# A change to a kernel

A Trainium2 kernel in Tile. Each change is traced through the code before it is run; then its result is given, and at the end why.

## The inputs

The reference program's inputs, by name, type and shape:

~~~text
x: float32 [4, 256, 64, 64]
L0_conv_smooth_w: float32 [256, 256, 3, 3]
L0_conv_smooth_b: float32 [256]
L0_conv_gn1_w: float32 [256]
L0_conv_gn1_b: float32 [256]
L0_conv_g_w: float32 [128, 256]
L0_conv_g_b: float32 [128]
L0_conv_theta_w: float32 [128, 256]
L0_conv_theta_b: float32 [128]
L0_conv_phi_w: float32 [128, 256]
L0_conv_phi_b: float32 [128]
L0_conv_w_w: float32 [256, 128]
L0_conv_w_b: float32 [256]
L0_conv_gn2_w: float32 [256]
L0_conv_gn2_b: float32 [256]
L1_conv_g_norm: float32 [1, 256, 1, 1]
L1_conv_w_qkv: float32 [384, 256]
L1_conv_w_out: float32 [256, 128]
L1_conv_b_out: float32 [256]
L1_conv_g_out: float32 [1, 256, 1, 1]
L2_conv_Wd1: float32 [8, 256]
L2_conv_bd1: float32 [8]
L2_conv_Wd2: float32 [2304, 8]
L2_conv_bd2: float32 [2304]
L2_conv_Wp1: float32 [8, 256]
L2_conv_bp1: float32 [8]
L2_conv_Wp2: float32 [65536, 8]
L2_conv_bp2: float32 [65536]
L2_conv_bias: float32 [256]
L3_conv_experts: float32 [4, 256, 256, 1, 1]
L3_conv_w1: float32 [64, 256]
L3_conv_w2: float32 [4, 64]
~~~

## The kernel

This version passes the check below. Parts that the changes do not touch are left out, as marked.

~~~python
from contextlib import ExitStack
import concourse.bass as bass
import concourse.tile as tile
from concourse import mybir
from concourse.masks import make_identity
from concourse._compat import with_exitstack
F32 = mybir.dt.float32
AF = mybir.ActivationFunctionType
ALU = mybir.AluOpType
AX = mybir.AxisListType
P = 128
NH = 2
HW = 64
N = HW * HW
CH = 1024
RB = 8
HEADS, HD = 4, 32
HID = HEADS * HD
R = 8
NE = 4
EH = 64
NQ = N // 512
GUARD_MAX, NORM2_MAX = (1e28, 1e25), 3600.0
# ... lines 24 to 37 stand in the diff
            for n in part:
                credit += n * self.rate
# ... lines 40 to 50 stand in the diff
    nc = tc.nc
    B = x.shape[0]
    cp = ctx.enter_context(tc.tile_pool(name="const", bufs=1))
    wk = ctx.enter_context(tc.tile_pool(name="work", bufs=1))
    sp = ctx.enter_context(tc.tile_pool(name="small", bufs=2))
    pp = ctx.enter_context(tc.tile_pool(name="ps", bufs=1, space=bass.MemoryType.PSUM))
    def k4(name):
        return wk.tile([P, CH], F32, tag="k4", name=name, bufs=10)
    pool4 = k4
    def k2(name):
        return wk.tile([P, 512], F32, tag="k2", name=name, bufs=6)
    def junk():
        return wk.tile([P, 512], F32, tag="junk", name="junk")
    def bank(name):
        return pp.tile([P, 512], F32, tag="bank", name=name, bufs=8)
    def tt(o, a, b, op):
        nc.vector.tensor_tensor(o, a, b, op)
    def stt(o, a, s, b, op0, op1):
        nc.vector.scalar_tensor_tensor(o, a, s, b, op0, op1)
    def add_by_dma(o, i):
        nc.gpsimd.dma_start(out=o, in_=i, accum_op=ALU.add)
    xp = cp.tile([P, NH, HW + 2, HW], F32, name="xp")
    big = cp.tile([P, NH, N], F32, name="big")
    tpg = cp.tile([P, 3, N], F32, name="tpg")
    ra = cp.tile([P, NH, IY, HW + 2], F32, name="ra")
# ... lines 76 to 82 stand in the diff
    nc.gpsimd.memset(ra[:, :, :, HW + 1:HW + 2], 0.0)
    def load_x(b):
        for h in range(NH):
            for q in range(2):
                rows = bass.ts(q, HW // 2)
                nc.sync.dma_start(out=xin[:, h, rows, :],
                                  in_=x[b, bass.ts(h, P), bass.ts(q, N // 2)].rearrange("p (y x) -> p y x", x=HW))
    load_x(0)
    def resident(name, src):
        t = cp.tile(list(src.shape), F32, name=name)
        nc.sync.dma_start(out=t, in_=src)
        return t
    bigf = big.rearrange("p h n -> p (h n)")
# ... lines 96 to 121 left out
    def block_average(name, k):
        member = sp.tile([P, P // k], F32, name=name + "_m", bufs=1)
# ... lines 124 to 136 left out
    ps = bank("ps_wn")
# ... lines 138 to 141 left out
    wmax = sp.tile([P, 1], F32, name="wmax", bufs=1)
    nc.vector.tensor_reduce(wmax, ps[:, 0:2 * HID], AX.X, ALU.max)
    for side in range(2):
        nc.vector.tensor_scalar(guard[:, side, B * NQ:B * NQ + 1], wmax, GUARD_MAX[side] / NORM2_MAX, None, ALU.mult)
    filters = tc.dram_tile([TY, NH, P, TX, NH, P], F32, name="filters")
    def transform_filter():
        taps = wc_s.rearrange("p h (i j) o -> p h i j o", i=3)
        across = bigf[:, NW:NW + 2 * NH * 3 * NH * P].rearrange("p (k h i o) -> p k h i o", k=2, h=NH, i=3)
        s = rt.rearrange("p h y x -> p (h y x)")[:, 0:NH * 3 * NH * P].rearrange("p (h i o) -> p h i o", h=NH, i=3)
        u = tpg.rearrange("p k n -> p (k n)").rearrange("p (a b h o) -> p a b h o", a=TY, b=TX, h=NH)
        for h in range(NH):
            tt(s[:, h], taps[:, h, :, 0], taps[:, h, :, 2], ALU.add)
            tt(across[:, 0, h], s[:, h], taps[:, h, :, 1], ALU.add)
            tt(across[:, 1, h], s[:, h], taps[:, h, :, 1], ALU.subtract)
        for b in range(TX):
            f = 0.5 if b in (1, 2) else 1.0
            w = [across[:, b - 1, :, i, :] if b in (1, 2) else taps[:, :, i, 0 if b == 0 else 2] for i in range(3)]
# ... lines 159 to 175 left out
    def stats_tile():
        return sp.tile([P, NH, 8, 6], F32, name="st")
    def group_finish(st, avg, eps, shift=None):
        mv = sp.tile([P, NH, 2], F32, name="mv")
        for h in range(NH):
            nc.vector.bn_aggr(mv[:, h, :], st[:, h, :, :].rearrange("p c s -> p (c s)"))
        if shift is not None:
            tt(mv[:, :, 0], mv[:, :, 0], shift, ALU.add)
        yield 1
        pm = bank("pm")
# ... lines 186 to 193 left out
        pv = bank("pv")
        nc.tensor.matmul(pv[:, 0:NH], avg, ev, start=True, stop=True)
        rstd = sp.tile([P, NH], F32, name="rstd")
# ... lines 197 to 199 left out
    def norm_bias(gm, rstd, shift):
        nb = sp.tile([P, NH], F32, name="nb")
        tt(nb, shift, gm, ALU.subtract)
        tt(nb, nb, rstd, ALU.mult)
        return nb
    def affine(gm, rstd, gw, gb, before, factor):
        sc = sp.tile([P, NH], F32, name="sc")
        sh = sp.tile([P, NH], F32, name="sh")
        tt(sc, rstd, gw, ALU.mult)
        tt(sh, before, gm, ALU.subtract)
        tt(sh, sh, sc, ALU.mult)
        tt(sh, sh, gb, ALU.add)
        if factor != 1.0:
            nc.vector.tensor_scalar(sc, sc, factor, None, ALU.mult)
            nc.vector.tensor_scalar(sh, sh, factor, None, ALU.mult)
        return sc, sh
    def negated(gm, rstd):
        nb = sp.tile([P, NH], F32, name="nb")
        stt(nb, gm, -1.0, rstd, ALU.mult, ALU.mult)
        return nb
    xs_d = tc.dram_tile([B, NH, P, N], F32, name="xs_d")
    wy_d = tc.dram_tile([B, NH, P, N], F32, name="wy_d")
    image = big.rearrange("p h (i k x) -> p h i k x", k=MY, x=HW)
    def rows_of(k, h=None):
        sel = slice(k, k + MY * (IY - 1) + 1, MY)
        return xp[:, :, sel, :] if h is None else xp[:, h, sel, :]
    def down(a):
        A, T = ra[:, :, :, 1:HW + 1], rt
        mul, add, sub = ALU.mult, ALU.add, ALU.subtract
# ... lines 229 to 239 left out
    def across(k):
        def col(j):
            return ra[:, :, :, j:j + MX * (IX - 1) + 1:MX]
        v = k4("v")
# ... lines 244 to 246 left out
    def convolve(w, b):
        st = stats_tile()
        for h in range(NH):
            for c in range(8):
                nc.vector.bn_stats(st[:, h, c, :], xin[:, h, bass.ts(c, RB), :].rearrange("p y x -> p (y x)"))
                yield 0.3
        _, gm, rstd = yield from group_finish(st, avg8, 1e-5)
        nb = negated(gm, rstd)
        for q in range(4):
            rows = bass.ts(q, HW // 4)
            nc.vector.tensor_scalar(xin[:, 0, rows, :], xin[:, 0, rows, :], gm[:, 0:1], rstd[:, 0:1],
                                    ALU.subtract, ALU.mult)
            nc.scalar.activation(xin[:, 1, rows, :], xin[:, 1, rows, :], AF.Identity,
                                 bias=nb[:, 1:2], scale=rstd[:, 1:2])
            yield 0.5
        st = stats_tile()
        def stats(k):
            for oh in range(NH):
                for s in range(2):
                    nc.vector.bn_stats(st[:, oh, 2 * k + s, :], image[:, oh, bass.ts(s, IY // 2), k, :])
        PRODUCTS = [(a, k) for a in range(TY) for k in (1, 2, 0, 3)]
        def load_filters(i):
            res = []
            for oh in range(NH):
                u = wk.tile([P, NH, P], F32, tag="u", name="u", bufs=4)
                nc.sync.dma_start(out=u, in_=filters[PRODUCTS[i][0], oh, :, PRODUCTS[i][1]])
                res.append(u)
            return res
        us = load_filters(0)
        for h in range(NH):
            nc.sync.dma_start(out=xs_d[b, h], in_=x[b, bass.ts(h, P), :])
        dst, one = [None] * NH, [None] * NH
        def products(a, k, v, u):
            ps = [bank("ps_conv") for _ in range(NH)]
            for oh in range(NH):
                for h in range(NH):
                    nc.tensor.matmul(ps[oh], u[oh][:, h, :], v[:, bass.ts(h, 512)], start=(h == 0), stop=(h == NH - 1))
                if k == 1:
                    one[oh] = k2("one").rearrange("p (y x) -> p y x", x=IX)
                    nc.scalar.copy(one[oh], ps[oh].rearrange("p (y x) -> p y x", x=IX))
            if k != 1:
                w.later(1, lambda: joined(a, k, ps))
        def joined(a, k, ps):
            for oh in range(NH):
                p = ps[oh].rearrange("p (y x) -> p y x", x=IX)
                if k == 2:
                    dst[oh] = image[:, oh, :, a, :] if a in (0, 1, 3) else k4("t").rearrange("p (y x) -> p y x", x=HW)
                even, odd = dst[oh][:, :, 0::2], dst[oh][:, :, 1::2]
# ... lines 295 to 297 left out
                elif k == 0:
# ... lines 299 to 301 left out
            if k == 3:
                for oh in range(NH):
                    w.later(1, lambda oh=oh, t=dst[oh]: rows_joined(a, oh, t))
                if a == 4:
                    for j in range(3):
                        w.later(2 + j, lambda j=j: stats(j))
        def rows_joined(a, oh, t):
            y0, y1, y2, y3 = (image[:, oh, :, j, :] for j in range(MY))
            if a == 2:
                tt(y2, y1, t, ALU.add)
                tt(y1, y1, t, ALU.subtract)
                tt(y0, y0, y2, ALU.add)
            elif a == 4:
                both = k4("both").rearrange("p (y x) -> p y x", x=HW)
                tt(both, y3, t, ALU.add)
                tt(y3, y3, t, ALU.subtract)
                tt(y0, y0, both, ALU.add)
# ... lines 319 to 321 left out
            elif a == 5:
                tt(y3, y3, t, ALU.add)
        for i, (a, k) in enumerate(PRODUCTS):
# ... lines 325 to 331 left out
            w.later(1, lambda a=a, k=k, v=v, u=u: products(a, k, v, u))
            yield 0.9
        yield from w.pending()
        stats(3)
        bias = vec_s[:, V_SB, :]
        _, gm, rstd = yield from group_finish(st, avg32, 1e-5, bias)
        sc, sh = affine(gm, rstd, vec_s[:, V_G1W, :], vec_s[:, V_G1B, :], bias, 1.0)
        for c in range(N // CH):
            cols = bass.ts(c, CH)
            for h in range(NH):
                nc.scalar.activation(big[:, h, cols], big[:, h, cols], AF.Relu, bias=sh[:, h:h + 1], scale=sc[:, h:h + 1])
                w.later(1, lambda h=h, cols=cols: add_by_dma(xs_d[b, h, :, cols], big[:, h, cols]))
                yield 0.3
    def project():
        for c in range(N // 512):
            cols = bass.ts(c, 512)
            for k in (1, 0):
                ps = bank("ps_tp")
                for h in range(NH):
                    nc.tensor.matmul(ps, wtpg_s[:, h, k, :], big[:, h, cols], start=(h == 0), stop=(h == NH - 1))
                nc.scalar.activation(tpg[:, k, cols], ps, AF.Identity, bias=btp_s[:, k:k + 1])
            ps = bank("ps_g").rearrange("p (j o) -> p j o", o=P)
            for j in range(4):
                for h in range(NH):
                    nc.tensor.matmul(ps[:, j, :], big[:, h, bass.ts(4 * c + j, P)], wtpg_s[:, h, 2, :],
# ... lines 357 to 359 left out
    NM = N // CH * 4
    wy_stats = {}
    def attend(b):
        probs, todo = {}, []
        st = wy_stats[b] = sp.tile([P, NH, 8, 6], F32, name="wy_st")
        def logits(i):
            q, m = divmod(i, NM)
            pr = k4("pr")
            for s in range(2):
                pf = bank("pf")
# ... lines 370 to 372 left out
        def ended(q, py, tot):
            at = b * NQ + q
            inv = wk.tile([P, 512], F32, tag="inv", name="inv")
            nc.vector.scalar_tensor_tensor(inv, tot[:, 0:512], 1.0, tot[:, 512:CH], ALU.mult, ALU.add,
                                           accum_out=guard[:, 0, at:at + 1])
            yield
            pss = bank("pss")
# ... lines 380 to 385 left out
            nc.scalar.activation(junk(), inv, AF.Copy, accum_out=guard[:, 1, at:at + 1])
            wt = k4("wt").rearrange("p (h n) -> p h n", h=NH)
            for h in range(NH):
                ps = bank("ps_wy")
                nc.tensor.matmul(ps, ww_s[:, bass.ts(h, P)], yt, start=True, stop=True)
                nc.scalar.copy(wt[:, h, :], ps)
            yield
            for h in range(NH):
                nc.vector.bn_stats(st[:, h, q, :], wt[:, h, :])
            nc.sync.dma_start(out=wy_d[b].rearrange("h p n -> p h n")[:, :, bass.ts(q, 512)], in_=wt)
        logits(0)
        for i in range(NQ * NM):
            q, m = divmod(i, NM)
            if m == 0:
                py = bank("py")
                tot = k4("tot")
# ... lines 402 to 405 left out
                                 start=(m == 0 and s == 0), stop=(m == NM - 1 and s == 1))
            if m == 1:
                tt(tot, probs[i - 1], probs[i], ALU.add)
            elif m > 1:
                tt(tot, tot, probs[i], ALU.add)
            for t in todo:
                next(t, None)
            if m == NM - 1:
                todo = [ended(q, py, tot)]
                next(todo[0])
            yield i + 1 < NQ * NM
# ... lines 417 to 447 stand in the diff
        NC = N // 512
        def normed(c):
            cols = bass.ts(c, 512)
            xg = k4("xg").rearrange("p (h n) -> p h n", h=NH)
            for h in range(NH):
                nc.scalar.activation(xg[:, h, :], big[:, h, cols], AF.Identity, bias=nb[:, h:h + 1], scale=rstd[:, h:h + 1])
            sq = k4("sq").rearrange("p (h n) -> p h n", h=NH)
            nc.scalar.activation(sq, xg, AF.Square)
            s2 = k2("s2")
            tt(s2, sq[:, 0, :], sq[:, 1, :], ALU.add)
            return xg, s2
        def norms(s2):
            ps = bank("ps_ss")
            for j in range(4):
                nc.tensor.matmul(ps[:, j:j + 1], s2[:, bass.ts(j, P)], ones[:, 0:1], start=True, stop=True)
            rinv = sp.tile([P, 4], F32, name="rinv", bufs=4)
# ... lines 464 to 466 left out
        def qkv(xg, rinv):
            qk = k4("qk").rearrange("p (j o) -> p j o", j=4)
            v1 = k4("v1")[:, 0:4 * (P + 1)].rearrange("p (j o) -> p j o", j=4)
            nc.gpsimd.memset(v1[:, :, P:P + 1], 1.0)
            for j in range(4):
                ps = bank("ps_qkv")
# ... lines 473 to 475 left out
                nc.scalar.activation(qk[:, j, :], ps[:, 0:2 * HID], AF.Exp, scale=rinv[:, j:j + 1])
                nc.scalar.activation(v1[:, j, 0:P], ps[:, 2 * HID:3 * HID], AF.Copy, scale=rinv[:, j:j + 1])
                yield 0.125
            q = qk[:, :, 0:HID].rearrange("p j (g d) -> p j g d", d=HD)
            qs = sp.tile([P, 4, HEADS], F32, name="qs", bufs=3)
# ... lines 481 to 484 left out
        def context(c, qk, v1):
            pt = bank("ps_qt")
            for j in range(4):
                nc.tensor.transpose(pt[:, bass.ts(j, P)], qk[:, j, 0:HID], ident)
            nc.scalar.copy(qT[:, bass.ts(c, 512)], pt)
# ... lines 490 to 492 left out
        ahead = normed(0)
        yield 1
        ready = ahead[0], norms(ahead[1])
        last = None
        for c in range(NC):
            if c + 1 < NC:
                ahead = normed(c + 1)
            yield 0.5
            if last is not None:
                context(c - 1, *last)
            last = yield from qkv(*ready)
            if c + 1 < NC:
                ready = ahead[0], norms(ahead[1])
        yield 1
        context(NC - 1, *last)
# ... lines 508 to 512 left out
        pt = bank("ps_cm")
        nc.tensor.transpose(pt[:, 0:P], cm, ident)
        cmT = k2("cmT")[:, 0:P]
        nc.scalar.copy(cmT, pt[:, 0:P])
        yield 1
        pw = bank("ps_w2")
# ... lines 519 to 522 left out
        st = stats_tile()
        def outputs(c):
            zr = sp.tile([P, 4], F32, name="zr", bufs=3)
            banks = []
            for s in range(2):
                ps = bank("ps_o").rearrange("p (j o) -> p j o", j=2)
                for j in range(2):
                    nc.tensor.matmul(ps[:, j, :], qT[:, bass.ts(4 * c + 2 * s + j, P)], w2, start=True, stop=True)
                for j in range(2):
                    nc.scalar.activation(junk()[:, 0:NH * P], ps[:, j, :], AF.Square, accum_out=zr[:, 2 * s + j:2 * s + j + 1])
                banks.append(ps)
            nc.vector.tensor_scalar(zr, zr, 1e-24, None, ALU.max)
            rsqrt(zr, zr)
            return zr, banks
# ... lines 537 to 542 stand in the diff
            cols = bass.ts(c, 512)
            for h in range(NH):
                pt = bank("ps_zt")
                for j in range(4):
                    nc.tensor.transpose(pt[:, bass.ts(j, P)], z[:, j, bass.ts(h, P)], ident)
                stt(big[:, h, cols], pt, gains[:, 1, h:h + 1], big[:, h, cols], ALU.mult, ALU.add)
                nc.vector.bn_stats(st[:, h, c, :], big[:, h, cols])
        last = None
        for c in range(NC):
            zb = outputs(c)
            yield 0.6
            if last is not None:
                added(c - 1, last)
            last = scaled(*zb)
            yield 0.6
        yield 1
        added(NC - 1, last)
        return st
    TAPS = [(i, j) for i in range(3) for j in range(3) if (i, j) != (1, 1)]
    def generated(w, b, big, k4, st, sh, diag):
        _, gm, rstd = yield from group_finish(st, avg8, 1e-5, sh)
        nb = norm_bias(gm, rstd, sh)
        off = sp.tile([P, NH], F32, name="off")
        tt(off, gm, sh, ALU.subtract)
# ... lines 567 to 569 left out
        pb1 = bank("ps_b1")
        for h in range(NH):
            nc.tensor.matmul(pb1[0:2 * R, 0:1], w1n[:, h, :], off[:, h:h + 1], start=(h == 0), stop=(h == NH - 1))
        b1n = sp.tile([2 * R, 1], F32, name="b1n")
        tt(b1n, b1_s, pb1[0:2 * R, 0:1], ALU.subtract)
        hs = sp.tile([2 * R, 8], F32, name="hs")
        pk = k2("pk")
        nc.sync.dma_start(out=pk, in_=bp2)
        def load_wp2(j):
            t = pool4("wp2").rearrange("p (r o) -> p r o", r=2)
            nc.sync.dma_start(out=t, in_=wp2[:, bass.ts(j, 2), :])
            return t
        for c in range(N // 512):
            ps = bank("ps_h")
            for h in range(NH):
                nc.tensor.matmul(ps[0:2 * R, :], w1n[:, h, :], big[:, h, bass.ts(c, 512)],
# ... lines 586 to 593 stand in the diff
        pd = sp.tile([2 * R, 2 * R], F32, name="pd")
        nc.vector.tensor_scalar(pd, ident[0:2 * R, 0:2 * R], pooled, 1.0 / N, ALU.mult, ALU.mult)
        yield 1
        ppl = bank("ps_pool")
        nc.tensor.matmul(ppl[:, 0:2 * R], ones[0:2 * R, :], pd, start=True, stop=True)
        pb = sp.tile([P, 2 * R], F32, name="pb")
        nc.vector.tensor_copy(pb, ppl[:, 0:2 * R])
        dkp = k2("dkp")[:, 0:NH * 9 * R].rearrange("p (k r) -> p k r", r=R)
        tt(dkp, wd2_s, pb[:, 0:R].unsqueeze(1).to_broadcast([P, NH * 9, R]), ALU.mult)
        dk = sp.tile([P, NH * 9], F32, name="dk")
        nc.vector.tensor_reduce(dk, dkp, AX.X, ALU.add)
        tt(dk, dk, bd2_s, ALU.add)
        st = stats_tile()
        rows = CH // HW
        PARTS = [(c, h) for c in range(N // CH) for h in range(NH)]
        def centre(i):
            c, h = PARTS[i]
            t = k4("dw")
            k = h * 9 + 4
            nc.scalar.activation(t.rearrange("p (y x) -> p y x", x=HW), xin[:, h, bass.ts(c, rows), :], AF.Copy, scale=dk[:, k:k + 1])
            return t
        def pointwise(c, s, dw):
            res = []
            for oh in range(NH):
                ps = bank("ps_pw")
                for h in range(NH):
                    nc.tensor.matmul(ps, pk[:, h * NH * P + oh * P:h * NH * P + (oh + 1) * P], dw[h][:, bass.ts(s, 512)],
                                     start=(h == 0), stop=(h == NH - 1))
                res.append(ps)
            w.later(1, lambda: pointwise_added(2 * c + s, res))
        def pointwise_added(c, res):
            cols = bass.ts(c, 512)
            for oh in range(NH):
                tt(big[:, oh, cols], res[oh], big[:, oh, cols], ALU.add)
                nc.vector.bn_stats(st[:, oh, c, :], big[:, oh, cols])
        def taps(i):
            c, h = PARTS[i]
            dst = dw[i].rearrange("p (y x) -> p y x", x=HW)
            for ty, tx in TAPS:
                dx = tx - 1
                x0, x1 = max(0, -dx), min(HW, HW - dx)
                k = h * 9 + 3 * ty + tx
# ... lines 636 to 655 stand in the diff
        dw = {mine[0]: centre(mine[0])}
        slices = [load_wp2(0), load_wp2(1)]
# ... lines 658 to 666 stand in the diff
                    if j % 2 == 1 and j // 2 + 2 < R // 2:
                        slices.append(load_wp2(j // 2 + 2))
# ... lines 669 to 674 stand in the diff
        yield 2
        yield from w.pending()
# ... lines 677 to 687 stand in the diff
        pool = sp.tile([P, NH], F32, name="rpool")
        tt(pool, mv[:, :, 0], gm, ALU.subtract)
        tt(pool, pool, rstd, ALU.mult)
        yield 1
        ph = bank("ps_hid")
        for h in range(NH):
            nc.tensor.matmul(ph[0:EH, 0:1], rw1_s[:, h, :], pool[:, h:h + 1], start=(h == 0), stop=(h == NH - 1))
        hid = sp.tile([EH, 1], F32, name="hid")
        nc.vector.tensor_scalar(hid, ph[0:EH, 0:1], 0.0, None, ALU.max)
        hb = k2("hb")[0:EH, 0:P]
        nc.vector.tensor_scalar(hb, ones[0:EH, :], hid, None, ALU.mult)
        yield 1
        pl = bank("ps_log")
        nc.tensor.matmul(pl[:, 0:NE], hb, rw2_s, start=True, stop=True)
        nm = sp.tile([P, 1], F32, name="lnm")
        nc.vector.tensor_reduce(nm, pl[:, 0:NE], AX.X, ALU.max, negate=True)
        al = sp.tile([P, NE], F32, name="al")
        asum = sp.tile([P, 1], F32, name="asum")
        nc.scalar.activation(al, pl[:, 0:NE], AF.Exp, bias=nm, accum_out=asum)
        nc.vector.reciprocal(asum, asum)
        nc.vector.tensor_scalar(al, al, asum, None, ALU.mult)
        wm = k2("wm")
        for j in range(NE):
            if j == 0:
                nc.vector.tensor_scalar(wm, ex[j // 2][:, j % 2, :], al[:, 0:1], None, ALU.mult)
# ... lines 713 to 747 stand in the diff
            for part in parts:
                yield from part(w)
# ... lines 750 to 755 stand in the diff
        count = iter(range(1 << 20))
        def take(name):
            i = next(count)
            return pool(name) if i % 2 else spare[i // 2 % len(spare)]
        return take
    transform_filter()
    run(Chain(lambda w: convolve(w, 0)).steps())
    run(project())
    E = mybir.EngineType
    with tc.manual_schedule(engines={E.PE, E.Activation, E.DVE, E.Pool, E.SP}):
        for b in range(B - 1):
            attention = attend(b)
# ... lines 768 to 784 stand in the diff
    nc = tc.nc
    B = x.shape[0]
    cp = ctx.enter_context(tc.tile_pool(name="const", bufs=1))
    slots = ctx.enter_context(tc.tile_pool(name="slots", bufs=9))
    tp = ctx.enter_context(tc.tile_pool(name="trans", bufs=2))
    sp = ctx.enter_context(tc.tile_pool(name="small", bufs=3))
    psf = ctx.enter_context(tc.tile_pool(name="psf", bufs=2, space=bass.MemoryType.PSUM))
    pst = ctx.enter_context(tc.tile_pool(name="pst", bufs=2, space=bass.MemoryType.PSUM))
    psa = ctx.enter_context(tc.tile_pool(name="psa", bufs=2, space=bass.MemoryType.PSUM))
    def slot(name):
        return slots.tile([P, N], F32, tag="slot", name=name)
    def wide(name):
        return psf.tile([P, CH], F32, tag="wide", name=name)
    def bank(name):
        return pst.tile([P, 512], F32, tag="bank", name=name)
    def acc(name):
        return psa.tile([P, 512], F32, tag="acc", name=name)
    def load_x(b):
        halves = []
        for h in range(NH):
            t = slot(f"x_{b}_{h}")
            for q in range(2):
                cols = bass.ts(q, N // 2)
                nc.sync.dma_start(out=t[:, cols], in_=x[b, h * P:(h + 1) * P, cols])
            halves.append(t)
# ... lines 810 to 853 left out
    def group_stats(src, avg, eps):
        st = sp.tile([P, NH, 8, 6], F32, name="st")
        mv = sp.tile([P, NH, 2], F32, name="mv")
        for h in range(NH):
            for c in range(8):
                nc.vector.bn_stats(st[:, h, c, :], src[h][:, bass.ts(c, 512)])
            nc.vector.bn_aggr(mv[:, h, :], st[:, h, :, :].rearrange("p c s -> p (c s)"))
# ... lines 861 to 870 left out
        rstd = sp.tile([P, NH], F32, name="rstd")
# ... lines 872 to 875 left out
    def affine(gm, rstd, gw, gb, factor):
        sc = sp.tile([P, NH], F32, name="sc")
        sh = sp.tile([P, NH], F32, name="sh")
        nc.vector.tensor_tensor(sc, rstd, gw, ALU.mult)
        nc.vector.tensor_tensor(sh, gm, sc, ALU.mult)
        nc.vector.tensor_tensor(sh, gb, sh, ALU.subtract)
        if factor != 1.0:
            nc.vector.tensor_scalar(sc, sc, factor, None, ALU.mult)
            nc.vector.tensor_scalar(sh, sh, factor, None, ALU.mult)
        return sc, sh
    def normalised(src, gm, rstd, name):
        res = []
        for h in range(NH):
            t = slot(f"{name}_{h}")
            for q in range(2):
                cols = bass.ts(q, N // 2)
                nc.vector.tensor_scalar(t[:, cols], src[h][:, cols], gm[:, h:h + 1], rstd[:, h:h + 1],
                                        ALU.subtract, ALU.mult)
            res.append(t)
        return res
    TAPS = [(1, 1)] + [(i, j) for i in range(3) for j in range(3) if (i, j) != (1, 1)]
    def window(dy, dx, row0, rows):
        y0, y1 = max(row0, -dy), min(row0 + rows, HW - dy)
        x0, x1 = max(0, -dx), min(HW, HW - dx)
        return (slice(y0 - row0, y1 - row0), slice(x0, x1)), (slice(y0 + dy, y1 + dy), slice(x0 + dx, x1 + dx))
    def image(t):
        return t.rearrange("p (y x) -> p y x", x=HW)
    def attention(b, theta, phi, g):
        NJ = N // CH
        for grp in range(N // 256):
            pT = [slot(f"pT_{b}_{grp}_{k}").rearrange("p (m n) -> p m n", n=256) for k in range(2)]
            for half in range(2):
                i = 2 * grp + half
                pr = slot(f"p_{b}_{i}")
                nm = sp.tile([P, NJ], F32, name="nm", bufs=6)
                es = sp.tile([P, NJ], F32, name="es", bufs=6)
                for j in range(NJ):
# ... lines 913 to 917 left out
                    nc.scalar.activation(pr[:, bass.ts(j, CH)], ps, AF.Exp, bias=nm[:, j:j + 1],
                                         accum_out=es[:, j:j + 1])
                nM = sp.tile([P, 1], F32, name="nM", bufs=6)
                nc.vector.tensor_reduce(nM, nm, AX.X, ALU.min)
                w = sp.tile([P, NJ], F32, name="w", bufs=6)
                nc.scalar.activation(w, nm, AF.Exp, bias=nM, scale=-1.0)
                nc.vector.tensor_tensor(es, es, w, ALU.mult)
                tot = sp.tile([P, 1], F32, name="tot", bufs=6)
# ... lines 926 to 928 left out
                for j in range(NJ):
                    cols = bass.ts(j, CH)
                    nc.vector.tensor_scalar(pr[:, cols], pr[:, cols], w[:, j:j + 1], None, ALU.mult)
                    for s in range(2):
                        q = 2 * j + s
                        pt = bank("ps_pt")
                        for k in range(4):
                            nc.tensor.transpose(pt[:, bass.ts(k, P)], pr[:, bass.ts(4 * q + k, P)], ident)
                        dst = pT[q // 4][:, 4 * (q % 4):4 * (q % 4) + 4, bass.ts(half, P)]
                        src = pt.rearrange("p (k n) -> p k n", n=P)
                        if s == 0:
                            nc.vector.tensor_copy(dst, src)
                        else:
                            nc.scalar.copy(dst, src)
            py = acc("ps_y")
            for m in range(N // P):
                nc.tensor.matmul(py[:, 0:256], g[:, bass.ts(m, P)], pT[m // 16][:, m % 16, :],
                                 start=(m == 0), stop=(m == N // P - 1))
            nc.vector.tensor_copy(theta[:, bass.ts(grp, 256)], py[:, 0:256])
    def layer0(b, r):
        _, gm, rstd = group_stats(r, avg8, 1e-5)
        xn = normalised(r, gm, rstd, f"xn0_{b}")
        xs = []
        for oh in range(NH):
            t = slot(f"xs_{b}_{oh}")
            for c in range(N // CH):
                ps = wide("ps_conv")
                for s in range(2):
                    row0 = (2 * c + s) * RB
                    dst = image(ps[:, bass.ts(s, 512)])
                    k = 0
                    for ty, tx in TAPS:
                        (oy, ox), (iy, ix) = window(ty - 1, tx - 1, row0, RB)
                        for h in range(NH):
                            nc.tensor.matmul(dst[:, oy, ox], wc_s[:, h, 3 * ty + tx, bass.ts(oh, P)],
                                             image(xn[h])[:, iy, ix], start=(k == 0), stop=(k == 17))
                            k += 1
                nc.scalar.activation(t[:, bass.ts(c, CH)], ps, AF.Identity, bias=vec_s[:, V_SB, oh:oh + 1])
            xs.append(t)
        _, gm, rstd = group_stats(xs, avg32, 1e-5)
        sc, sh = affine(gm, rstd, vec_s[:, V_G1W, :], vec_s[:, V_G1B, :], 1.0)
        for c in range(N // CH):
            for h in range(NH):
                cols = bass.ts(c, CH)
                nc.scalar.activation(xs[h][:, cols], xs[h][:, cols], AF.Relu,
                                     bias=sh[:, h:h + 1], scale=sc[:, h:h + 1])
        theta, phi, g = slot(f"theta_{b}"), slot(f"phi_{b}"), slot(f"g_{b}")
        for c in range(N // CH):
            for k, dst in ((0, theta), (1, phi)):
                ps = wide("ps_tp")
                for s in range(2):
                    for h in range(NH):
                        nc.tensor.matmul(ps[:, bass.ts(s, 512)], wtpg_s[:, h, k, :],
                                         xs[h][:, bass.ts(2 * c + s, 512)], start=(h == 0), stop=(h == NH - 1))
                if k == 0:
                    nc.scalar.activation(dst[:, bass.ts(c, CH)], ps, AF.Identity, bias=btp_s[:, 0:1])
                else:
                    nc.vector.tensor_scalar(dst[:, bass.ts(c, CH)], ps, btp_s[:, 1:2], None, ALU.add)
            ps = wide("ps_g")
            for j in range(CH // P):
                for h in range(NH):
                    nc.tensor.matmul(ps[:, bass.ts(j, P)], xs[h][:, bass.ts(c * (CH // P) + j, P)],
                                     wtpg_s[:, h, 2, :], start=(h == 0), stop=(h == NH - 1))
            nc.vector.tensor_tensor(g[:, bass.ts(c, CH)].rearrange("p (j o) -> p j o", o=P),
                                    ps.rearrange("p (j o) -> p j o", o=P),
                                    bg_s.unsqueeze(1).to_broadcast([P, CH // P, P]), ALU.add)
        for h in range(NH):
            for c in range(N // CH):
                cols = bass.ts(c, CH)
                nc.gpsimd.tensor_tensor(r[h][:, cols], r[h][:, cols], xs[h][:, cols], ALU.add)
        attention(b, theta, phi, g)
        wy = []
        for oh in range(NH):
            t = slot(f"wy_{b}_{oh}")
            for c in range(N // CH):
# ... lines 1004 to 1007 left out
                nc.scalar.activation(t[:, bass.ts(c, CH)], ps, AF.Identity, bias=vec_s[:, V_WB, oh:oh + 1])
            wy.append(t)
        _, gm, rstd = group_stats(wy, avg32, 1e-5)
        sc, sh = affine(gm, rstd, vec_s[:, V_G2W, :], vec_s[:, V_G2B, :], 0.1)
        for h in range(NH):
            for c in range(N // CH):
                cols = bass.ts(c, CH)
                nc.scalar.activation(wy[h][:, cols], wy[h][:, cols], AF.Identity,
                                     bias=sh[:, h:h + 1], scale=sc[:, h:h + 1])
                nc.vector.tensor_tensor(r[h][:, cols], r[h][:, cols], wy[h][:, cols], ALU.add)
    def layer1(b, r):
        NB = N // P
        _, gm, rstd = group_stats(r, avg8, 1e-5)
        xg = normalised(r, gm, rstd, f"xg_{b}")
        pss = acc("ps_ss")
        for c in range(N // 512):
# ... lines 1024 to 1035 left out
        for j2 in range(NB // 2):
# ... lines 1037 to 1042 left out
            for o, dst in ((0, q), (1, k)):
                nc.vector.tensor_tensor(dst[:, bass.ts(j2, 2 * HID)].rearrange("p (s o) -> p s o", s=2),
                                        ps[:, :, bass.ts(o, HID)], rb, ALU.mult)
            for s in range(2):
                j = 2 * j2 + s
                nc.scalar.activation(v[:, bass.ts(j, HID)], ps[:, s, bass.ts(2, HID)], AF.Copy,
                                     scale=rinv[:, j:j + 1])
        qT = slot(f"qT_{b}")
        G = 8
        for c in range(NB // G):
# ... lines 1053 to 1062 left out
            for s in range(2):
                pt = bank("ps_qt")
                for i in range(4):
                    nc.tensor.transpose(pt[:, bass.ts(i, P)], q[:, bass.ts(c * G + 4 * s + i, P)], ident)
                nc.scalar.copy(qT[:, bass.ts(2 * c + s, 512)], pt)
        km = sp.tile([P, P], F32, name="km", bufs=1)
        nc.vector.tensor_reduce(km, k.rearrange("p (j d) -> p d j", d=HID), AX.X, ALU.max)
        pk = bank("ps_km")
# ... lines 1071 to 1073 left out
        kd = sp.tile([P, P], F32, name="kd", bufs=1)
        nc.vector.tensor_scalar(kd, ident, kmax, None, ALU.mult)
        pkb = bank("ps_kb")
        nc.tensor.matmul(pkb[:, 0:P], ones, kd, start=True, stop=True)
        kmb = sp.tile([P, P], F32, name="kmb", bufs=1)
        nc.vector.tensor_copy(kmb, pkb[:, 0:P])
        for c in range(4):
            kc = k[:, bass.ts(c, CH)]
# ... lines 1082 to 1091 left out
        cm = sp.tile([P, P], F32, name="cm", bufs=1)
# ... lines 1093 to 1097 left out
        w2 = sp.tile([P, NH * P], F32, name="w2", bufs=1)
        nc.vector.tensor_scalar(w2, pw[:, 0:NH * P], rk, float(HD) ** -0.5, ALU.mult, ALU.mult)
        for c in range(NB // 4):
            ps = wide("ps_o").rearrange("p (j o) -> p j o", j=4)
            for j in range(4):
                nc.tensor.matmul(ps[:, j, :], qT[:, bass.ts(4 * c + j, P)], w2, start=True, stop=True)
            z = tp.tile([P, 4, NH * P], F32, tag="t4k", name="z")
            nc.vector.tensor_tensor(z, ps, bo_s.unsqueeze(1).to_broadcast([P, 4, NH * P]), ALU.add)
            zr = sp.tile([P, 4], F32, name="zr")
            for j in range(4):
                junk = tp.tile([P, NH * P], F32, tag="junk", name="junk")
                nc.scalar.activation(junk, z[:, j, :], AF.Square, accum_out=zr[:, j:j + 1])
            nc.vector.tensor_scalar(zr, zr, 1e-24, None, ALU.max)
            nc.scalar.activation(zr, zr, AF.Sqrt)
            nc.vector.reciprocal(zr, zr)
            nc.vector.tensor_tensor(z, z, zr.unsqueeze(2).to_broadcast([P, 4, NH * P]), ALU.mult)
# ... lines 1114 to 1120 left out
    def layer2(b, r):
        wp2_s = slot(f"wp2_{b}").rearrange("p (r o) -> p r o", r=R)
        nc.sync.dma_start(out=wp2_s, in_=wp2)
        _, gm, rstd = group_stats(r, avg8, 1e-5)
# ... lines 1125 to 1147 left out
        dw = [slot(f"dw_{b}_{h}") for h in range(NH)]
        for part in range(2):
            rows = HW // 2
            for h in range(NH):
                dst = image(dw[h][:, bass.ts(part, N // 2)])
# ... lines 1153 to 1177 left out
    def layer3(b, r):
        ex = slot(f"ex_{b}")[:, 0:NE * NH * NH * P].rearrange("p (k o) -> p k o", k=NE)
        nc.sync.dma_start(out=ex, in_=experts)
        mv, gm, rstd = group_stats(r, avg8, 1e-5)
# ... lines 1182 to 1200 left out
        wm = tp.tile([P, NH, NH * P], F32, tag="t2k", name="wm")
# ... lines 1202 to 1216 left out
    for b in range(B):
# ... lines 1218 to 1220 left out
        ahead = load_x(b + 1) if b + 1 < B else None
# ... lines 1222 to 1224 left out
def conv_preact_kernel(ctx: ExitStack, tc: tile.TileContext, *args):
    nc = tc.nc
    B = args[0].shape[0]
# ... lines 1228 to 1238 left out
    with tc.tile_pool(name="guard_ps", bufs=1, space=bass.MemoryType.PSUM) as gps:
# ... lines 1240 to 1245 left out
def _laid_out(i):
# ... lines 1247 to 1251 left out
    tpg = np.stack([i["L0_conv_theta_w"], i["L0_conv_phi_w"], i["L0_conv_g_w"]])
# ... lines 1253 to 1276 left out
def kernel(**inputs):
# ... lines 1278 to 1284 left out
    for name, a in _laid_out({k: _np.asarray(v) for k, v in inputs.items()}).items():
        a = _np.ascontiguousarray(a)
        arrays[f"in_{name}_dram"] = a
        args.append(nc.dram_tensor(f"in_{name}_dram", a.shape, _mybir.dt.from_np(a.dtype), kind="ExternalInput").ap())
    shape = inputs["x"].shape
    args.append(nc.dram_tensor("out_0_dram", (shape[0], NH * P, N), _mybir.dt.float32, kind="ExternalOutput").ap())
    with _tile.TileContext(nc) as tc:
        conv_preact_kernel(tc, *args)
    res = _run(nc, [arrays], core_ids=[0])
    return _np.asarray(res.results[0]["out_0_dram"]).reshape(shape)
~~~

## The check

Each version is built for the chip and then run in the instruction-level simulator with its race detector on. The run must end, and the outputs must be finite and agree with the reference within bounds. A version can fail by a data race, a semaphore race, a deadlock, NaN or inf, wrong values, a read of memory that it has not written, or a refusal by the build. The simulator fills memory that was never written with NaN and refuses most reads of bytes that still belong to an earlier tile. Tile gives a tile its slot at its first write; tiles of one tag take their slots in the order in which the code first writes them, while other ready work may be reordered; a deadlock over slots is found when the kernel is built. The race detector takes semaphore waits and drains, with what follows from them, as order. Queue order serves between TensorE's matmuls and transposes, except in the row-tile case below; on another engine it does not order a compute instruction's write after an earlier compute instruction's read, whatever the distance. It also counts as data races, when nothing orders them, two engines on one PSUM bank and 32-partition quadrant, reads included; two matmuls from different row tiles of one tiling mode into one bank and quadrant; and two Pool instructions in which different Q7 cores both read or both write the same 16 partitions, the cores being counted from each operand's start partition. A wait on an engine's compute instruction covers its earlier compute instructions. Most reads of SBUF or PSUM bytes last written under another tensor's name are refused, padding included.

## Change 1, to the kernel above

~~~diff
--- before.py
+++ after.py
@@ -24,14 +24,31 @@
 V_SB, V_G1W, V_G1B, V_WB, V_G2W, V_G2B, V_GN, V_GO, V_L2B = range(9)
 TY, MY, TX, MX = 6, 4, 4, 2
 IY, IX = HW // MY, HW // MX
+CNT=[0]; N_B=[0]
+def list_count(g):
+    for k in g:
+        N_B[0]+=1
+        yield k
 class Chain:
-    def __init__(self, layers, rate=1.0):
+    def __init__(self, layers, rate=1.0, held=()):
         self.layers, self.rate, self.due = layers(self), rate, []
+        self.held, self.room = held, 0
+    def fill(self):
+        if self.room > 0 and self.held:
+            self.room -= 1
+            self.later(1, self.held.pop(0)())
     def later(self, n, f):
         self.due.append((n, f))
     def pending(self):
         while self.due:
             yield 1
+    def tick(self):
+        due = [(k - 1, f) for k, f in self.due]
+        self.due = [d for d in due if d[0] > 0]
+        for k, f in due:
+            if k <= 0:
+                f()
+        self.fill()
     def steps(self):
         credit = 0.0
         for part in (self.layers, self.pending()):
@@ -40,11 +57,7 @@
                 while credit >= 1:
                     credit -= 1
                     yield
-                    due = [(k - 1, f) for k, f in self.due]
-                    self.due = [d for d in due if d[0] > 0]
-                    for k, f in due:
-                        if k <= 0:
-                            f()
+                    self.tick()
 @with_exitstack
 def conv_preact_fast(ctx: ExitStack, tc: tile.TileContext, guard, x, wc, wtpg, ww, wqkv, wout, w1cat, wd2,
                      bd2, wp2, bp2, experts, rw1, rw2, vec, btp, bg, bo, b1cat, out):
@@ -76,7 +89,8 @@
     rt = cp.tile([P, NH, IY, HW], F32, name="rt")
     theta, phi, g = tpg[:, 0, :], tpg[:, 1, :], tpg[:, 2, :]
     xin = xp[:, :, 1:HW + 1, :]
-    qT = xp.rearrange("p h y x -> p h (y x)")[:, 0, HW:HW + N]
+    x_cols = xp.rearrange("p h y x -> p h (y x)")[:, :, HW:HW + N]
+    qT = x_cols[:, 0, :]
     nc.gpsimd.memset(xp[:, :, 0, :], 0.0)
     nc.gpsimd.memset(xp[:, :, HW + 1, :], 0.0)
     nc.gpsimd.memset(ra[:, :, :, 0:1], 0.0)
@@ -417,31 +431,39 @@
         for t in todo:
             for _ in t:
                 yield
-    def nonlocal_out(w, b, big, k4):
+    def nonlocal_out(w, b, big, k4, xs_in):
         PARTS = [(c, h) for c in range(N // CH) for h in range(NH)]
         def load_parts(i):
             c, h = PARTS[i]
-            wy, xs = k4("wy"), k4("xs")
+            wy = k4("wy")
             nc.sync.dma_start(out=wy, in_=wy_d[b, h, :, bass.ts(c, CH)])
+            if xs_in is not None:
+                return wy, xs_in[:, h, bass.ts(c, CH)]
+            xs = k4("xs")
             nc.sync.dma_start(out=xs, in_=xs_d[b, h, :, bass.ts(c, CH)])
             return wy, xs
-        parts = [load_parts(0), load_parts(1)]
+        ahead = 2 if xs_in is None else 6
+        parts = [load_parts(i) for i in range(ahead)]
+        if xs_in is not None:
+            yield 1
+        w.room += 2
         bias = vec_s[:, V_WB, :]
         _, gm, rstd = yield from group_finish(wy_stats[b], avg32, 1e-5, bias)
         sc, sh = affine(gm, rstd, vec_s[:, V_G2W, :], vec_s[:, V_G2B, :], bias, 0.1)
         st = stats_tile()
         for i, (c, h) in enumerate(PARTS):
             cols = bass.ts(c, CH)
-            if i + 2 < len(PARTS):
-                parts.append(load_parts(i + 2))
             wy, xs = parts[i]
             stt(big[:, h, cols], wy, sc[:, h:h + 1], xs, ALU.mult, ALU.add)
+            if i + ahead < len(PARTS):
+                parts.append(load_parts(i + ahead))
             yield 0.6
             for s in range(2):
                 nc.vector.bn_stats(st[:, h, 2 * c + s, :], big[:, h, bass.ts(2 * c + s, 512)])
             yield 0.6
         return st, sh
-    def linear_attention(w, b, big, qT, k4, st, sh):
+    def linear_attention(w, b, big, qT, k4, st, sh, alone):
+        w.room += 2
         _, gm, rstd = yield from group_finish(st, avg8, 1e-5, sh)
         nb = norm_bias(gm, rstd, sh)
         pctx = bank("ps_ctx")
@@ -537,6 +559,10 @@
         def scaled(zr, banks):
             z = k4("z").rearrange("p (j o) -> p j o", j=4)
             for s in range(2):
+                if alone and s == 0:
+                    for j in range(2):
+                        nc.scalar.activation(z[:, j, :], banks[0][:, j, :], AF.Copy, scale=zr[:, j:j + 1])
+                    continue
                 tt(z[:, bass.ts(s, 2), :], banks[s], zr[:, bass.ts(s, 2)].unsqueeze(2).to_broadcast([P, 2, NH * P]), ALU.mult)
             return z
         def added(c, z):
@@ -586,8 +612,11 @@
                                  start=(h == 0), stop=(h == NH - 1))
             nc.scalar.activation(junk()[0:2 * R, :], ps[0:2 * R, :], AF.Relu, bias=b1n, accum_out=hs[:, c:c + 1])
             h, q = c % 2, c // 2
-            nc.scalar.activation(xin[:, h, bass.ts(q, CH // HW), :], big[:, h, bass.ts(q, CH)].rearrange("p (y x) -> p y x", x=HW),
-                                 AF.Identity, bias=nb[:, h:h + 1], scale=rstd[:, h:h + 1])
+            normed = xin[:, h, bass.ts(q, CH // HW), :], big[:, h, bass.ts(q, CH)].rearrange("p (y x) -> p y x", x=HW)
+            if diag is not None and h == 1:
+                nc.vector.tensor_scalar(*normed, rstd[:, h:h + 1], nb[:, h:h + 1], ALU.mult, ALU.add)
+            else:
+                nc.scalar.activation(*normed, AF.Identity, bias=nb[:, h:h + 1], scale=rstd[:, h:h + 1])
             yield 0.5
         pooled = sp.tile([2 * R, 1], F32, name="pooled")
         nc.vector.tensor_reduce(pooled, hs, AX.X, ALU.add)
@@ -636,20 +665,25 @@
                 stt(dst[:, :, x0:x1], xp[:, h, c * rows + ty:c * rows + ty + rows, x0 + dx:x1 + dx], dk[:, k:k + 1],
                     dst[:, :, x0:x1], ALU.mult, ALU.add)
                 yield 0.62
-        def taps_by_products(i):
-            c, h = PARTS[i]
-            dw[i] = k4("dw")
-            for s in range(2):
-                ps = bank("ps_dw")
-                dst = ps.rearrange("p (y x) -> p y x", x=HW)
-                for n, (ty, tx) in enumerate([(1, 1)] + TAPS):
-                    dx = tx - 1
-                    x0, x1 = max(0, -dx), min(HW, HW - dx)
-                    y0 = (2 * c + s) * RB + ty
-                    nc.tensor.matmul(dst[:, :, x0:x1], diag[:, 3 * ty + tx, :], xp[:, h, y0:y0 + RB, x0 + dx:x1 + dx],
-                                     start=(n == 0), stop=(n == 8))
-                nc.scalar.copy(dw[i][:, bass.ts(s, 512)], ps)
+        def taps_by_products(parts):
+            for i in parts:
+                c, h = PARTS[i]
+                dw[i] = k4("dw")
+                for s in range(2):
+                    ps = bank("ps_dw")
+                    dst = ps.rearrange("p (y x) -> p y x", x=HW)
+                    for n, (ty, tx) in enumerate([(1, 1)] + TAPS):
+                        dx = tx - 1
+                        x0, x1 = max(0, -dx), min(HW, HW - dx)
+                        y0 = (2 * c + s) * RB + ty
+                        nc.tensor.matmul(dst[:, :, x0:x1], diag[:, 3 * ty + tx, :], xp[:, h, y0:y0 + RB, x0 + dx:x1 + dx],
+                                         start=(n == 0), stop=(n == 8))
+                        if n == 8:
+                            nc.scalar.copy(dw[i][:, bass.ts(s, 512)], ps)
+                        yield
         mine = [i for i, (c, h) in enumerate(PARTS) if diag is None or h == 0 or c == 0]
+        others = [i for i in range(len(PARTS)) if i not in mine]
+        products, credit = taps_by_products(others), 0.0
         if diag is not None:
             for k in range(9):
                 nc.scalar.activation(diag[:, k, :], ident, AF.Copy, scale=dk[:, 9 + k:10 + k])
@@ -658,9 +692,12 @@
         for n, i in enumerate(mine):
             if n + 1 < len(mine):
                 dw[mine[n + 1]] = centre(mine[n + 1])
-            if diag is not None and i + 3 not in mine and i % 2 == 0 and i + 3 < len(PARTS):
-                taps_by_products(i + 3)
-            yield from taps(i)
+            for wait in taps(i):
+                credit += 18 * len(others) / (8 * (len(mine) - 1))
+                while credit >= 1:
+                    credit -= 1
+                    next(products, None)
+                yield wait
             if n == 0:
                 for j in range(R):
                     stt(pk, slices[j // 2][:, j % 2, :], pb[:, R + j:R + j + 1], pk, ALU.mult, ALU.add)
@@ -669,6 +706,9 @@
                     yield 0.35
             c, h = PARTS[i]
             if h == NH - 1 or i + 1 not in mine:
+                if n == len(mine) - 1:
+                    for _ in products:
+                        pass
                 d = [dw[2 * c + h] for h in range(NH)]
                 for s in range(2):
                     w.later(1 + s, lambda c=c, s=s, d=d: pointwise(c, s, d))
@@ -677,11 +717,12 @@
         sh2 = sp.tile([P, NH], F32, name="sh2")
         tt(sh2, sh, vec_s[:, V_L2B, :], ALU.add)
         return st, sh2
-    def mixed(w, b, big, k4, st, sh):
+    def mixed(w, b, big, k4, st, sh, held):
         ex = []
         for j in range(NE // 2):
             ex.append(pool4("ex").rearrange("p (k o) -> p k o", k=2))
             nc.sync.dma_start(out=ex[j], in_=experts[:, bass.ts(j, 2), :])
+        w.room += 7
         mv, gm, rstd = yield from group_finish(st, avg8, 1e-5, sh)
         off = sp.tile([P, NH], F32, name="off")
         tt(off, gm, sh, ALU.subtract)
@@ -713,35 +754,49 @@
             else:
                 stt(wm, ex[j // 2][:, j % 2, :], al[:, j:j + 1], wm, ALU.mult, ALU.add)
             yield 0.5
-        wm = wm.rearrange("p (h o) -> p h o", h=NH)
+        mix = wm.rearrange("p (h o) -> p h o", h=NH)
+        wm = []
         for h in range(NH):
-            nc.vector.tensor_scalar(wm[:, h, :], wm[:, h, :], rstd[:, h:h + 1], None, ALU.mult)
+            wm.append(mix[:, h, :] if held is None else wk.tile([P, NH * P], F32, tag="u", name="wmh", bufs=4))
+            nc.vector.tensor_scalar(wm[h], mix[:, h, :], rstd[:, h:h + 1], None, ALU.mult)
         yield 1
         pb3 = bank("ps_b3")
         for oh in range(NH):
             for h in range(NH):
-                nc.tensor.matmul(pb3[:, oh:oh + 1], wm[:, h, bass.ts(oh, P)], off[:, h:h + 1],
+                nc.tensor.matmul(pb3[:, oh:oh + 1], wm[h][:, bass.ts(oh, P)], off[:, h:h + 1],
                                  start=(h == 0), stop=(h == NH - 1))
         b3 = sp.tile([P, NH], F32, name="b3")
         tt(b3, sh, pb3[:, 0:NH], ALU.subtract)
-        for c in range(N // 512):
+        def product(c, oh):
             cols = bass.ts(c, 512)
-            for oh in range(NH):
-                ps = bank("ps_ex")
-                for h in range(NH):
-                    nc.tensor.matmul(ps, wm[:, h, bass.ts(oh, P)], big[:, h, cols], start=(h == 0), stop=(h == NH - 1))
+            ps = bank("ps_ex")
+            for h in range(NH):
+                nc.tensor.matmul(ps, wm[h][:, bass.ts(oh, P)], big[:, h, cols], start=(h == 0), stop=(h == NH - 1))
+            def added():
                 res = k2("res")
                 stt(res, ps, b3[:, oh:oh + 1], big[:, oh, cols], ALU.add, ALU.add)
-                w.later(1, lambda oh=oh, cols=cols, res=res: nc.sync.dma_start(out=out[b, bass.ts(oh, P), cols], in_=res))
-                yield 0.1
-    def tail(b, big, qT, k4=k4, diag=None):
+                return lambda: nc.sync.dma_start(out=out[b, bass.ts(oh, P), cols], in_=res)
+            return added
+        for c in range(N // 512):
+            for oh in range(NH):
+                if held is not None:
+                    held.append(lambda c=c, oh=oh: lambda added=product(c, oh): added()())
+                else:
+                    w.later(1, product(c, oh)())
+                    yield 0.1
+    def tail(b, big, qT, k4=k4, diag=None, xs_in=None, held=None):
         def layers(w):
-            st, sh = yield from nonlocal_out(w, b, big, k4)
-            st = yield from linear_attention(w, b, big, qT, k4, st, sh)
+            st, sh = yield from nonlocal_out(w, b, big, k4, xs_in)
+            st = yield from linear_attention(w, b, big, qT, k4, st, sh, diag is not None)
             st, sh = yield from generated(w, b, big, k4, st, sh, diag)
             if b + 2 < B:
                 load_x(b + 2)
-            yield from mixed(w, b, big, k4, st, sh)
+            elif b + 2 == B:
+                for h in range(NH):
+                    for q in range(2):
+                        half_image = bass.ts(q, N // 2)
+                        nc.sync.dma_start(out=x_cols[:, h, half_image], in_=xs_d[b + 1, h, :, half_image])
+            yield from mixed(w, b, big, k4, st, sh, held)
         return layers
     def both(*parts):
         def layers(w):
@@ -750,6 +805,7 @@
         return layers
     def run(*steps):
         for _ in steps[0]:
+            CNT[0] += 1
             for s in steps[1:]:
                 next(s, None)
     def in_turns(spare, pool):
@@ -768,17 +824,32 @@
             parts = [tail(b - 1, big, qT)] if b > 0 else []
             if b == 0:
                 load_x(1)
+            CNT[0]=0
             run(Chain(both(*parts, lambda w: convolve(w, b + 1)), 1.5 if b == 0 else 0.86).steps(), attention)
+            print('steps', b, CNT[0])
             while next(attention, False):
                 pass
             run(project(), attention)
-        attention, before = attend(B - 1), Chain(tail(B - 2, big, qT), 3.4).steps()
-        run(attention, before)
+        held = []
         spare = [t.rearrange("p h y x -> p h (y x)")[:, h, 0:CH] for t in (ra, rt) for h in range(NH)]
         diag = tpg[:, NH, 0:9 * P].rearrange("p (k q) -> p k q", k=9)
-        last = Chain(tail(B - 1, tpg[:, 0:NH, :], tpg[:, NH, :], in_turns(spare, k4), diag)).steps()
-        run(last, before, before, before, before)
-        run(before)
+        attention = attend(B - 1)
+        CNT[0]=0
+        run(Chain(tail(B - 2, big, qT, held=held), 1.24).steps(), attention)
+        end = Chain(tail(B - 1, tpg[:, 0:NH, :], tpg[:, NH, :], in_turns(spare, k4), diag, x_cols), held=held)
+        last = end.steps()
+        while next(attention, False):
+            pass
+        print('steps last', CNT[0], len(held)); next(last); CNT[0]=0
+        for room, _ in zip((2, 0, 2, 1), attention):
+            end.room += room
+            end.tick()
+            if room == 2:
+                end.fill()
+        run(last); print('last steps', CNT[0], len(held))
+        while held or end.due:
+            end.room += 1
+            end.tick()
 @with_exitstack
 def conv_preact_general(ctx: ExitStack, tc: tile.TileContext, x, wc, wtpg, ww, wqkv, wout, w1cat, wd2,
                        bd2, wp2, bp2, experts, rw1, rw2, vec, btp, bg, bo, b1cat, out):
~~~

### Trace

1. The diff in order.
 - Constants: `CNT`, `N_B`, `list_count`. Python counters, no instruction.
 - `Chain`: `held`, `room`, `fill`, `tick`. The due loop moves into `tick`, with a `fill` after it.
 - `x_cols`: a view of `xp`, rows 1 to 64. `qT` is its half 0.
 - `nonlocal_out`: `xs_in`, `ahead` 2 or 6, loads issued after the use, one more yield, `room += 2`.
 - `linear_attention`: `alone`, `room += 2`. `scaled` does bank 0 on ScalarE when alone.
 - `generated`: the h == 1 normalisation goes to VectorE when `diag` is given. `taps_by_products` becomes a generator paced by `credit`.
 - `mixed`: `held`, `room += 7`, `wm` as a list (tag "u" when held), products as closures.
 - `tail`: `xs_in`, `held`, a load of `xs_d[b + 1]` into `x_cols`.
 - Driver: tail B-2 runs beside attention B-1 at rate 1.24. The last tail is primed once, attention drains in a `zip`, then the rest runs.

2. `Chain`. Ordinary chains have `held=()`, so `if self.room > 0 and self.held` is false and `w.room += 2` is harmless. `tick` replaces `self.due` before it calls the functions, so their `later` calls survive. Behaviour for old chains is unchanged.

3. A held entry. `lambda c=c, oh=oh: lambda added=product(c, oh): added()()`. Popping it and calling it evaluates the default, so both matmuls are issued into one `ps_ex`. The returned function goes to `later(1)`. One tick later `added()` writes `res` and returns the DMA lambda, which the second call issues. c and oh are bound as defaults and `cols` is local to `product`. All 16 products (8 times 2) keep their own values.

4. Do the operands of held products live until then? `big` of image B-2: the last tail gets `tpg[:, 0:NH, :]` as its `big` and writes no byte of the real one. `wm[h]` is a "u" tile `[P, 256]`, the size of `u` (NH*P). Convolutions are over by then, 2 of 4 slots serve, and the last `mixed` has `held=None` and takes none. `b3` has `bufs=2`: the last tail's `b3` takes the other slot. `mix` is read by `tensor_scalar` before its k2 slot goes back. The line `wm[h]` with `rstd[:, h:h+1]` consumes `rstd` at once. All are alive.

5. Do the pops end? Room given: 5 at most in the `zip`, then 2 + 2 + 7, so 16 or a little less. The final `while held or end.due` adds one per tick and ends. `w.pending()` inside `generated` may be prolonged by a fill, but each fill costs a unit of room.

6. `nonlocal_out` for the last image. `take` alternates: index 0 spare[0], 1 pool, 2 spare[1], 3 pool, 4 spare[2], 5 pool, then 6 spare[3], 7 pool. There are 8 wy tiles over 4 spares with no reuse. Part i is consumed before load i + 6. Only 4 pool tiles of 10 are needed. `linear_attention` starts at index 8, even as before: xg spare, sq pool, qk spare, v1 pool. qk of c is taken at offset 4 + 4c and read by `context` before its spare returns 8 takes later. Nothing is overwritten while needed.

7. Does the priming `next(last)` read `wy_d` too early? It loads parts 0 to 5, c = 0..2, columns 0 to 3071, which are q = 0..5. Only q = 7 (3584 to 4095) is unfinished. q = 6 ended during the next NM steps. The priming stops at `yield 1`, before `group_finish(wy_stats[b], ...)`, and parts 6 and 7 load in `run(last)`. So program order has every wy write before its read if attention is exhausted.

8. Is it exhausted? `while next(attention, False)` stops on the yield of the last i. What remains are the yields of `ended(7)` after its first. `zip` pulls at most 4 times. The printed yields are one after `inv` and one after the wy copies. Lines 380 to 385 are left out. With up to two yields there, three remain and the fourth pull finishes `bn_stats` and the store. Three hidden yields in those six lines would leave it suspended. The printed lines show no such thing. If attention already passed its False inside `run`, fewer pulls remain, which is safe.

9. Slots around the priming. The SP loads wait for spares and for k4 tiles whose readers were written earlier. `wt` comes later and finds a slot: 3 wy tiles, `tot` and the last probabilities are under 10. The SP queue has no load that waits for a later instruction. That closes the deadlock question here.

10. `x_cols`. `elif b + 2 == B` occurs in tail B-2, after `generated` has finished its `pending()`, so the taps' reads of `xp` are earlier accesses and Tile orders the load after them. `xs_d[B-1]` was stored and accumulated in `convolve(B-1)`, whose pending was drained. The Trainium skill's DMA page says one DMA may read what another writes only after its completion semaphore. These are tracked DRAM and SBUF tiles, so Tile supplies that wait. The view covers columns 64 to 4159 of each half, all of it written by the two half loads. The last tail's qT is `tpg[:, NH, :]`, so `x_cols` stays whole until `generated` overwrites `xin`, after the last `stt`.

11. `scaled` when alone: ScalarE reads `banks[0]`, VectorE `banks[1]`, different "bank" tiles. The skill's PSUM page makes two engines on one bank and quadrant at once an error, reads included; two tiles here are two banks. The scale is a `[P, 1]` slice, legal. The DVE form `x * rstd + nb` equals the Identity activation.

12. The product generator. `mine` = 0, 1, 2, 4, 6, `others` = 3, 5, 7. Credit per tap is 18*3/(8*4) = 1.6875, exact in binary. After part 0: 13.5. After part 1: 27, so dw[3] (18) is done before its pointwise at n = 2. After n = 2: 40.5, dw[5] (36) done. After n = 3: 54, dw[7] done. The last `for _ in products` only closes. All 54 calls occur, each bank gets n = 0 start to n = 8 stop, then the copy. `dw` is bound before the first `next`, and `diag` is written before too. With `diag` None, `others` is empty and credit adds 0.

13. Takes in that stage: dw 0, 1, 3, 2, 5, 4, 7, 6, eight takes and four on spares, without reuse. Banks: one `ps_dw`, up to four `ps_pw`, at most one from a held product, below 8. In `linear_attention`: `pctx`, a few short ones, one or two `ps_ex`, also below 8.

14. Concurrency of tail B-2 with attention B-1: k4 use falls, since loads now follow the use, two parts ahead (4 tiles). The old overlap of two tails is gone, which eases small tiles. No new SBUF tile of note is added.

15. Weighing. No fault follows from the printed lines. The riskiest new access is the early load of `wy_d`, closed by `ahead` = 6 covering only q up to 5 together with the `yield 1` before the statistics. The residual doubt is the number of yields in the hidden lines of `ended`, and slot pressure that cannot be fully counted. The forecast is that the version passes.

Verdict before the run: it passes the check (chance of passing: 80 in 100).

### Result

The version passed the check.

## Why change 1 passed

A near version produced NaN or inf:

~~~text
output 0 (4, 256, 64, 64): relative error nan (under 2e-2 is asked for); farthest at (2, 0, 48, 0): nan for -0.4631584584712982; 327680 of 4194304 elements are not finite
~~~

From that version to this one:

~~~diff
--- before.py
+++ after.py
@@ -836,5 +836,5 @@
         attention = attend(B - 1)
         CNT[0]=0
-        run(Chain(tail(B - 2, big, qT, held=held), 2.0).steps(), attention)
+        run(Chain(tail(B - 2, big, qT, held=held), 1.24).steps(), attention)
         end = Chain(tail(B - 1, tpg[:, 0:NH, :], tpg[:, NH, :], in_turns(spare, k4), diag, x_cols), held=held)
         last = end.steps()
@@ -848,4 +848,7 @@
                 end.fill()
         run(last); print('last steps', CNT[0], len(held))
+        while held or end.due:
+            end.room += 1
+            end.tick()
 @with_exitstack
 def conv_preact_general(ctx: ExitStack, tc: tile.TileContext, x, wc, wtpg, ww, wqkv, wout, w1cat, wd2,
~~~

The easiest place to break is the hand-out of the 16 deferred products of image B-2. `fill` issues one only while `room` is positive. Tail B-1 adds 2 + 2 + 7 = 11; at most 4 more come from `zip((2, 0, 2, 1), attention)`, which adds only while `attention` still yields. The line that keeps it right is `while held or end.due:` with `end.room += 1` and `end.tick()`: it empties the list whatever was handed out before.

The near version lacked that loop and ran tail B-2 at rate 2.0. Its message counts 327680 non-finite elements, and 327680 / (128 * 512) = 5 products. The farthest, (2, 0, 48, 0), is image B-2, column 48 * 64 = 3072, so c = 6, oh = 0, inside the last five (c = 5, oh = 1 onward). Most likely `run` had already exhausted `attention`: printed yields of the tail alone, doubled, exceed the 128 steps of `NQ * NM`. The `zip` then gave nothing and five output blocks were never written. No run of rate 1.24 alone, without the loop, is shown. The rule comes from the code; the NaN fill of unwritten memory is the checker's.

On a chip. No chip run of this version is shown, and a pass in the simulator leaves that open.

The trace in hindsight. The forecast was right. Step 5 decided it: it names the final `while held or end.due` and that it ends, but calls the total "16 or a little less". With `attention` exhausted the code gives 11, which is the near version's case, and step 15 ranked the `wy_d` load as riskiest instead. One false count: step 6, "qk of c is taken at offset 4 + 4c", fails at c = 7, where no `normed` precedes it and the offset is 30, not 32; harmless. Step 8 rested on left-out lines of `ended`, and steps 9 and 13 on partial slot counts. The pass settles those doubts for this build: the last statistics and `wy_d` store were issued, and no slot cycle arose.

To carry over. When work is deferred into a list and released by credits handed out in a loop tied to another generator, count the credits with that generator already exhausted, and look for an unconditional drain at the end.
